# A change to a kernel

A Trainium2 kernel in Tile for eight cores. Each change is traced through the code before it is run; then its result is given, and at the end why.

## The inputs

From the reference program:

~~~python
kernel_name = 'mk_sandwich_d1_jaxref_r8_1c7572'
~~~

The reference program's inputs, by name, type and shape, before any split over the cores:

~~~text
L0_attn_hidden_states: bfloat16 [2, 1024, 128]
L0_attn_W_basis: bfloat16 [64, 128]
L0_attn_W_v: bfloat16 [128, 128]
L0_attn_b_v: bfloat16 [128]
L0_attn_W_o: bfloat16 [128, 128]
L0_attn_b_o: bfloat16 [128]
L0_ffn_gate_w: bfloat16 [64, 128]
L0_ffn_gate_bias: bfloat16 [64]
L0_ffn_Wg: bfloat16 [64, 88, 128]
L0_ffn_Wu: bfloat16 [64, 88, 128]
L0_ffn_Wd: bfloat16 [64, 128, 88]
L0_ffn_Sg: bfloat16 [176, 128]
L0_ffn_Su: bfloat16 [176, 128]
L0_ffn_Sd: bfloat16 [128, 176]
~~~

## The kernel

This version passes the check below.

~~~python
import concourse.bass as bass
from concourse import mybir
from concourse.kernels.custom_comms.operand import get_peer_info
from concourse.libnrt import ArmIdentity
BF = mybir.dt.bfloat16
F32 = mybir.dt.float32
ACT = mybir.ActivationFunctionType
ALU = mybir.AluOpType
AX = mybir.AxisListType
NEG = -1.0e30
EPS = 1e-5
ARMS = 512
EVAC = {1, 3, 5, 8, 10, 11, 13, 14, 16, 17, 19}
POOL_SU = {1, 3, 5}
POOL_R = {1, 3, 5, 7, 9, 11, 13, 15, 17, 19}
def input_shard_spec():
    return {"L0_attn_hidden_states": ("core_a", None, None)}
def kernel(tc, ins, outs):
    with tc.manual_schedule():
        _body(tc, tc.nc, ins, outs[0])
def _body(tc, nc, ins, out):
    x_d = ins["L0_attn_hidden_states"][0].rearrange("(f p n) c -> p f n c", f=2, p=128)
    wg_d = ins["L0_ffn_Wg"][:, :, :].rearrange("e i h -> (e i) h")
    wu_d = ins["L0_ffn_Wu"][:, :, :].rearrange("e i h -> (e i) h")
    wd_d = ins["L0_ffn_Wd"][:, :, :]
    with (
        tc.sbuf_pool(name="const", bufs=1) as cp,
        tc.sbuf_pool(name="work", bufs=1) as wp,
        tc.sbuf_pool(name="ffn", bufs=8) as fp,
        tc.psum_pool(name="ps", bufs=1) as ps,
    ):
        def bank(k, dt=F32, name="b"):
            return ps.tile([128, 512 if dt == F32 else 1024], dt, tag=f"b{k}", name=f"{name}_{k}")
        def wt(shape, dt, name):
            return wp.tile(shape, dt, name=name)
        def ct(shape, dt, name):
            return cp.tile(shape, dt, name=name)
        x_sb = ct([128, 2, 4, 128], BF, "x_sb")
        wb = ct([64, 128], BF, "wb")
        wo = ct([128, 128], BF, "wo")
        wv = ct([128, 128], BF, "wv")
        bv = ct([128, 1], BF, "bv")
        bo = ct([1, 128], BF, "bo")
        gw = ct([64, 128], BF, "gw")
        gb = ct([1, 64], BF, "gb")
        sd = ct([128, 176], BF, "sd")
        wgT = ct([128, 5632], BF, "wgT")
        wuT = ct([128, 5632], BF, "wuT")
        wd = ct([128, 128, 44], BF, "wd")
        sgT = ct([128, 176], BF, "sgT")
        suT = ct([128, 176], BF, "suT")
        zt = ct([128, 256], BF, "zt")
        nc.gpsimd.memset(zt[:], 0.0)
        nc.sync.dma_start(out=x_sb[:, 0], in_=x_d[:, 0])
        nc.scalar.dma_start(out=x_sb[:, 1], in_=x_d[:, 1])
        nc.sync.dma_start(out=wb[:], in_=ins["L0_attn_W_basis"][:, :])
        nc.sync.dma_start(out=wo[:], in_=ins["L0_attn_W_o"][:, :])
        nc.gpsimd.dma_start(out=wv[:], in_=ins["L0_attn_W_v"][:, :])
        nc.gpsimd.dma_start(out=bv[:], in_=ins["L0_attn_b_v"][:].rearrange("(p o) -> p o", o=1))
        nc.gpsimd.dma_start(out=bo[:], in_=ins["L0_attn_b_o"][:].rearrange("(o p) -> o p", o=1))
        nc.sync.dma_start_transpose(out=wgT[:], in_=wg_d)
        nc.sync.dma_start_transpose(out=wuT[:], in_=wu_d)
        nc.sync.dma_start(out=wd[0:128:2], in_=wd_d[:, :, 0:44])
        nc.sync.dma_start(out=wd[1:128:2], in_=wd_d[:, :, 44:88])
        nc.sync.dma_start(out=sd[:], in_=ins["L0_ffn_Sd"][:, :])
        nc.sync.dma_start_transpose(out=sgT[:], in_=ins["L0_ffn_Sg"][:, :])
        nc.sync.dma_start_transpose(out=suT[:], in_=ins["L0_ffn_Su"][:, :])
        j_ve = nc.vector.snap(nc.vector.partition_id() % 4)
        every = [ct([128, 8, 128], BF, f"every{b}") for b in range(2)]
        for b in range(2):
            nc.vector.memset(every[b][:], 0.0)
        epst = ct([128, 1], F32, "epst")
        nc.vector.memset(epst[:], EPS)
        ones = ct([128, 128], BF, "ones")
        nc.vector.memset(ones[:], 1.0)
        halft = ct([128, 1], F32, "halft")
        nc.vector.memset(halft[:], 0.5)
        mhalf = ct([128, 1], F32, "mhalf")
        nc.vector.memset(mhalf[:], -0.5)
        ones1 = ct([1, 128], BF, "ones1")
        nc.vector.memset(ones1[:], 1.0)
        vaug = ct([128, 8, 129], BF, "vaug")
        nc.vector.memset(vaug[:, :, 128:129], 1.0)
        scr = ct([128, 1], F32, "scr")
        nc.scalar.activation(scr[:], epst[:], ACT.Sqrt)
        m_pe = nc.tensor.snap((3 - nc.tensor.partition_id() % 4) * 128)
        ident = ct([128, 128], BF, "ident")
        nc.gpsimd.affine_select(
            out=ident[:], in_=ones[:], pattern=[[-1, 128]], compare_op=ALU.is_equal, fill=0.0,
            base=0, channel_multiplier=1,
        )
        ident32 = ct([128, 128], F32, "ident32")
        wq = ct([128, 7, 128], BF, "wq")
        for a, b, base in ((0, 4, 0), (4, 7, -1)):
            nc.gpsimd.affine_select(
                out=wq[:, a:b, :], in_=zt[:, 0:128].unsqueeze(1).to_broadcast([128, b - a, 128]),
                pattern=[[0, b - a], [-1, 128]], compare_op=ALU.is_ge, fill=NEG, base=base, channel_multiplier=1,
            )
        wq_f = wq[:].rearrange("p n q -> p (n q)")
        mq = wq_f[:, bass.ds(m_pe, 512)]
        nc.gpsimd.dma_start(out=gw[:], in_=ins["L0_ffn_gate_w"][:, :])
        pws = [bank(3)]
        def spin(k, n=256):
            for _ in range(k):
                nc.tensor.matmul(pws[0][:, 0:n], lhsT=zt[:, 0:128], rhs=zt[:, 0:n], start=True, stop=True)
        spin(8)
        pA = bank(1)
        nc.tensor.matmul(pA[:, 0:128], lhsT=wb[:], rhs=wb[:], start=True, stop=True)
        pT = bank(2, BF)
        nc.tensor.transpose(pT[:, 0:128], wo[:], ident[:])
        A_sb = ct([128, 128], BF, "A_sb")
        woT = ct([128, 128], BF, "woT")
        spin(5)
        xn = ct([128, 8, 128], BF, "xn")
        xnT = ct([128, 8, 128], BF, "xnT")
        xqT = ct([128, 256], BF, "xqT")
        xnT_flat = xnT[:].rearrange("p b q -> p (b q)")
        st = [wt([128, 4, 6], F32, f"st{f}") for f in range(2)]
        mv = [wt([128, 4, 2], F32, f"mv{f}") for f in range(2)]
        sdv = [wt([128, 4], F32, f"sdv{f}") for f in range(2)]
        rs = [wt([128, 4], F32, f"rs{f}") for f in range(2)]
        nmr = [wt([128, 4], F32, f"nmr{f}") for f in range(2)]
        def stats(f, n):
            nc.vector.bn_stats(st[f][:, n, :], x_sb[:, f, n, :])
        def aggr(f, n):
            nc.vector.bn_aggr(mv[f][:, n, :], st[f][:, n, :])
        def root(f):
            nc.scalar.activation(sdv[f][:], mv[f][:, :, 1], ACT.Sqrt, bias=epst[:])
        def recip(f):
            nc.vector.reciprocal(rs[f][:], sdv[f][:])
        def negmean(f):
            nc.vector.scalar_tensor_tensor(nmr[f][:], mv[f][:, :, 0], -1.0, rs[f][:], ALU.mult, ALU.mult)
        def norm(f, n, eng):
            o, i = xn[:, f * 4 + n, :], x_sb[:, f, n, :]
            if eng is nc.scalar:
                nc.scalar.activation(o, i, ACT.Identity, scale=rs[f][:, n : n + 1], bias=nmr[f][:, n : n + 1])
            else:
                eng.tensor_scalar(o, i, mv[f][:, n, 0:1], rs[f][:, n : n + 1], ALU.subtract, ALU.mult)
        def turn(f, px, tiles):
            for n in tiles:
                nc.tensor.transpose(px[:, n * 128 : (n + 1) * 128], xn[:, f * 4 + n, :], ident[:])
        cols = {}
        def col(name, b, n=1):
            if (name, b) not in cols:
                cols[name, b] = wt([128, n], F32, f"{name}{b}")
            return cols[name, b]
        xqs = [x_sb[:, b, bass.ds(j_ve, 1), :].rearrange("p o c -> p (o c)") for b in range(2)]
        def ln_x(b):
            nc.vector.tensor_scalar(col("x64", b, 128)[:], xqs[b], 1.0 / 64, None, ALU.mult)
        def ln_y(b):
            nc.vector.tensor_scalar(
                col("vx", b)[:], mv[b][:, bass.ds(j_ve, 1), 1:2].rearrange("p o c -> p (o c)"), EPS, None, ALU.add
            )
        dst0 = xnT[:, 0:4, :].rearrange("p b c -> p (b c)")
        dst1 = xnT[:, 4:8, :].rearrange("p b c -> p (b c)")
        qT = wt([128, 256], BF, "qT")
        M_sb = ct([128, 128], BF, "M_sb")
        bbc = ct([128, 128], F32, "bbc")
        for n in range(4):
            stats(0, n)
        for n in range(4):
            aggr(0, n)
        root(0)
        stats(1, 0)
        stats(1, 1)
        recip(0)
        norm(0, 3, nc.gpsimd)
        stats(1, 2)
        negmean(0)
        stats(1, 3)
        norm(0, 0, nc.scalar)
        nc.scalar.copy(woT[:], pT[:, 0:128])
        for n in range(4):
            aggr(1, n)
        root(1)
        norm(0, 1, nc.vector)
        norm(0, 2, nc.vector)
        nc.gpsimd.dma_start(out=gb[:], in_=ins["L0_ffn_gate_bias"][:].rearrange("(o p) -> o p", o=1))
        nc.scalar.copy(A_sb[:], pA[:, 0:128])
        px0 = bank(5, BF)
        turn(0, px0, (0, 3, 1, 2))
        pM = bank(4)
        nc.tensor.matmul(pM[:, 0:128], lhsT=wv[:], rhs=woT[:], start=True, stop=True)
        pB = bank(2)
        nc.tensor.matmul(pB[:, 0:128], lhsT=bv[:].to_broadcast([128, 128]), rhs=woT[:], start=True, stop=False)
        nc.tensor.matmul(pB[:, 0:128], lhsT=ones1[:], rhs=bo[:], start=False, stop=True)
        recip(1)
        norm(1, 3, nc.gpsimd)
        nc.gpsimd.tensor_copy(ident32[:], ident[:])
        for n in range(3):
            norm(1, n, nc.vector)
        nc.scalar.copy(dst0[:], px0[:, 0:512])
        nc.scalar.copy(M_sb[:], pM[:, 0:128])
        nc.scalar.copy(bbc[:], pB[:, 0:128])
        nc.vector.tensor_copy(xqT[:, 0:128], px0[:, bass.ds(j_ve * 128, 128)])
        pSA = bank(6)
        nc.tensor.matmul(pSA[:], lhsT=ident[:], rhs=mq, start=True, stop=False, skip_group_check=True)
        pSB1 = bank(3)
        nc.tensor.matmul(pSB1[:], lhsT=ident[:], rhs=mq, start=True, stop=False, skip_group_check=True)
        px1 = bank(1, BF)
        turn(1, px1, range(4))
        pQA = bank(4)
        nc.tensor.matmul(pQA[:, 0:128], lhsT=A_sb[:], rhs=xqT[:, 0:128], start=True, stop=True)
        nc.scalar.copy(qT[:, 0:128], pQA[:, 0:128])
        ln_x(0)
        nc.vector.tensor_copy(xqT[:, 128:256], px1[:, bass.ds(j_ve * 128, 128)])
        ln_y(0)
        ln_y(1)
        nc.scalar.copy(dst1[:], px1[:, 0:512])
        nc.scalar.activation(scr[:], epst[:], ACT.Exp)
        def keymask(pS):
            for n in range(4):
                nc.tensor.matmul(
                    pS[:, n * 128 : (n + 1) * 128], lhsT=wq_f[:, bass.ds(m_pe + n * 128, 128)], rhs=ident[:],
                    start=(n == 0), stop=False, skip_group_check=True,
                )
        def scores_t(pS, grp):
            f = 0 if grp < 2 else 1
            qh = 0 if grp == 0 else 1
            for n in range(4):
                nc.tensor.matmul(
                    pS[:, n * 128 : (n + 1) * 128], lhsT=xnT[:, f * 4 + n, :], rhs=qT[:, qh * 128 : (qh + 1) * 128],
                    start=(grp == 1 and n == 0), stop=False, skip_group_check=True,
                )
        def probs(grp, pS):
            qh = 0 if grp == 0 else 1
            nc.tensor.matmul(
                pS[:].rearrange("p (n q) -> p n q", n=4),
                lhsT=negm[:, qh : qh + 1].to_broadcast([128, 128]),
                rhs=ident[:].unsqueeze(1).to_broadcast([128, 4, 128]),
                start=False, stop=True, skip_group_check=True,
            )
        def expo(grp, pS):
            pe = wt([128, 4, 128], BF, f"pe{grp}")
            nc.scalar.activation(pe[:].rearrange("p n q -> p (n q)"), pS[:], ACT.Exp, scale=0.125)
            return pe
        def vproj(f, pV):
            for n in range(4):
                nc.tensor.matmul(
                    pV[:, n * 128 : (n + 1) * 128], lhsT=xnT[:, f * 4 + n, :], rhs=M_sb[:],
                    start=(n == 0), stop=(n == 3), skip_group_check=True,
                )
        def attend(pO, srcs, k, total):
            for pe, base in srcs:
                for n in range(4):
                    nc.tensor.matmul(
                        pO[:, 0:129], lhsT=pe[:, n, :], rhs=vaug[:, base + n, :],
                        start=(k == 0), stop=(k == total - 1),
                    )
                    k += 1
        negm = wt([128, 2], BF, "negm")
        gwc = ct([64, 128], F32, "gwc")
        gsum = wt([64, 2], F32, "gsum")
        mB = wt([128, 2], F32, "mB")
        pS0 = bank(0)
        pQB = bank(7)
        nc.tensor.matmul(pQB[:, 0:128], lhsT=A_sb[:], rhs=xqT[:, 128:256], start=True, stop=True)
        nc.tensor.matmul(pSA[:], lhsT=qT[:, 0:128], rhs=xnT_flat[:, 0:512], start=False, stop=True, skip_group_check=True)
        nc.vector.tensor_copy(qT[:, 128:256], pQB[:, 0:128])
        pSB0 = bank(5)
        nc.tensor.matmul(pSB0[:], lhsT=qT[:, 128:256], rhs=xnT_flat[:, 0:512], start=True, stop=True)
        keymask(pS0)
        nc.tensor.matmul(pSB1[:], lhsT=qT[:, 128:256], rhs=xnT_flat[:, 512:1024], start=False, stop=True, skip_group_check=True)
        pS2 = bank(4)
        keymask(pS2)
        nc.vector.tensor_reduce(negm[:, 0:1], pSA[:], AX.X, ALU.max, negate=True)
        nc.vector.tensor_reduce(mB[:, 0:1], pSB0[:], AX.X, ALU.max)
        nc.vector.tensor_reduce(mB[:, 1:2], pSB1[:], AX.X, ALU.max)
        nc.vector.tensor_reduce(negm[:, 1:2], mB[:], AX.X, ALU.max, negate=True)
        scores_t(pS0, 0)
        probs(0, pS0)
        pe0 = expo(0, pS0)
        pV = [bank(2), bank(6)]
        pS1 = bank(1)
        for f in range(2):
            vproj(f, pV[f])
            nc.vector.tensor_tensor(
                vaug[:, f * 4 : f * 4 + 4, 0:128], pV[f][:].rearrange("p (n c) -> p n c", n=4),
                bbc[:].unsqueeze(1).to_broadcast([128, 4, 128]), ALU.add,
            )
            if f == 0:
                scores_t(pS1, 1)
        nc.scalar.activation(gwc[:], gw[:], ACT.Copy, accum_out=gsum[:, 0:1])
        probs(1, pS1)
        pe1 = expo(1, pS1)
        scores_t(pS2, 2)
        probs(2, pS2)
        pe2 = expo(2, pS2)
        nc.scalar.mul(gsum[:, 1:2], gsum[:, 0:1], -1.0 / 256)
        nc.scalar.activation(gwc[:], gw[:], ACT.Identity, scale=0.5, bias=gsum[:, 1:2])
        nc.scalar.activation(scr[:], epst[:], ACT.Silu)
        pO = [bank(7, name="pO"), bank(3, name="pO")]
        attend(pO[0], [(pe0, 0)], 0, 4)
        ln_x(1)
        attend(pO[1], [(pe1, 0)], 0, 8)
        attend(pO[1], [(pe2, 4)], 4, 8)
        SE = float(EPS ** 0.5)
        hT = ct([128, 256], BF, "hT")
        hTl = ct([128, 256], BF, "hTl")
        x1 = [wt([128, 128], F32, f"x1{b}") for b in range(2)]
        hh = [wt([128, 128], BF, f"hh{b}") for b in range(2)]
        hl = [wt([128, 128], BF, f"hl{b}") for b in range(2)]
        h32 = [wt([128, 128], F32, f"h32{b}") for b in range(2)]
        w = [wt([128, 128], F32, f"w{b}") for b in range(2)]
        def ln_a(b):
            V = nc.vector
            V.bn_stats(col("st1", b, 6)[:], pO[b][:, 0:128])
            V.tensor_scalar(col("es", b)[:], pO[b][:, 128:129], SE, None, ALU.mult)
        def ln_b(b):
            V = nc.vector
            V.bn_aggr(col("mv1", b, 2)[:], col("st1", b, 6)[:])
        def ln_c(b):
            V = nc.vector
            V.scalar_tensor_tensor(
                col("ve1", b)[:], col("es", b)[:], col("es", b)[:], col("mv1", b, 2)[:, 1:2], ALU.mult, ALU.add
            )
            nc.gpsimd.tensor_tensor(col("sd1", b)[:], col("ve1", b)[:], halft[:], ALU.pow)
        def ln_u(b):
            V = nc.vector
            U, mu = pO[b][:, 0:128], col("mv1", b, 2)[:, 0:1]
            V.scalar_tensor_tensor(
                col("ux", b, 128)[:], U, mu, col("x64", b, 128)[:], ALU.subtract, ALU.mult, accum_out=col("cx", b)[:]
            )
        def ln_k(b):
            var = col("mv1", b, 2)[:, 1:2]
            nc.vector.scalar_tensor_tensor(
                col("k0", b)[:], col("ve1", b)[:], col("vx", b)[:], var, ALU.mult, ALU.add
            )
        def ln_v(b):
            nc.vector.scalar_tensor_tensor(
                col("ve2", b)[:], col("cx", b)[:], col("sd1", b)[:], col("k0", b)[:], ALU.mult, ALU.add
            )
            nc.gpsimd.tensor_tensor(col("r2", b)[:], col("ve2", b)[:], mhalf[:], ALU.pow)
        def ln_w(b):
            nc.vector.scalar_tensor_tensor(w[b][:], xqs[b], col("sd1", b)[:], pO[b][:, 0:128], ALU.mult, ALU.add)
        def ln_m(b):
            mx = mv[b][:, bass.ds(j_ve, 1), 0:1].rearrange("p o c -> p (o c)")
            nc.vector.scalar_tensor_tensor(
                col("m2", b)[:], mx, col("sd1", b)[:], col("mv1", b, 2)[:, 0:1], ALU.mult, ALU.add
            )
        def ln_r1(b):
            nc.vector.reciprocal(col("r1", b)[:], col("sd1", b)[:])
        def ln_h(b):
            nc.vector.tensor_scalar(hh[b][:], w[b][:], col("m2", b)[:], col("r2", b)[:], ALU.subtract, ALU.mult)
        def resid(b):
            nc.gpsimd.tensor_scalar(
                x1[b][:], w[b][:], col("mv1", b, 2)[:, 0:1], col("r1", b)[:], ALU.subtract, ALU.mult
            )
        def wide(n, name):
            return wt([128, 2, n], F32, name)
        th2, sc2 = wide(64, "th2"), wide(64, "sc2")
        rw = wt([128, 2, 64, 2], BF, "rw")
        def grp(t):
            return t[:].rearrange("p (g e) -> p g e", g=8)
        def route(b):
            V = nc.vector
            sf, sf2, mk, mr, wsel = (col(n, b, 64) for n in ("sf", "sf2", "mk", "mr", "wsel"))
            m1, m2, gs, t8, gm, v8 = (col(n, b, 8) for n in ("m1", "mm", "gs", "t8", "gm", "v8"))
            ws = col("ws", b)
            yield V.scalar_tensor_tensor(sf[:], th2[:, b, :], 0.5, gbias[:], ALU.mult, ALU.add)
            yield V.tensor_reduce(m1[:], grp(sf), AX.X, ALU.max)
            yield V.match_replace(sf2[:], m1[:], sf[:], NEG)
            yield V.tensor_reduce(m2[:], grp(sf2), AX.X, ALU.max)
            yield V.tensor_tensor(gs[:], m1[:], m2[:], ALU.add)
            yield V.max(t8[:], gs[:])
            yield V.tensor_tensor(gm[:], gs[:], t8[:, 3:4].to_broadcast([128, 8]), ALU.is_ge)
            yield V.tensor_tensor(grp(mk), grp(sf), gm[:].unsqueeze(2).to_broadcast([128, 8, 8]), ALU.mult)
            yield V.max(v8[:], mk[:])
            yield V.match_replace(mr[:], v8[:], mk[:], NEG)
            yield V.scalar_tensor_tensor(wsel[:], mr[:], 0.5 * NEG, sc2[:, b, :], ALU.is_le, ALU.mult, accum_out=ws[:])
            yield V.tensor_scalar(ws[:], ws[:], 1e-20, None, ALU.add)
            yield V.reciprocal(ws[:], ws[:])
            yield V.tensor_scalar(
                rw[:, b], wsel[:].unsqueeze(2).to_broadcast([128, 64, 2]), ws[:], 2.5, ALU.mult, ALU.mult
            )
        gbias = ct([128, 64], F32, "gbias")
        gwT = ct([128, 64], F32, "gwT")
        pG = bank(0)
        nc.tensor.matmul(pG[:, 0:64], lhsT=ones1[:], rhs=gb[:], start=True, stop=True)
        pT2 = bank(5)
        nc.tensor.transpose(pT2[:, 0:64], gwc[:], ident32[0:64, 0:64])
        nc.scalar.activation(gbias[:], pG[:, 0:64], ACT.Identity, bias=halft[:])
        nc.scalar.copy(gwT[:], pT2[:, 0:64])
        wT = ct([128, 2, 128], F32, "wT")
        pW = [bank(1), bank(4)]
        pL = [bank(0), bank(5)]
        pH = [bank(2, BF, "pH"), None]
        def turn_w(b):
            nc.tensor.transpose(pW[b][:, 0:128], w[b][:], ident32[:])
            nc.scalar.copy(wT[:, b, :], pW[b][:, 0:128])
        def logits(b):
            nc.tensor.matmul(pL[b][:, 0:64], lhsT=wT[:, b, :], rhs=gwT[:], start=True, stop=True)
        def tanh(b):
            nc.scalar.activation(th2[:, b, :], pL[b][:, 0:64], ACT.Tanh, scale=col("r2", b)[:])
        def turn_h(b):
            nc.tensor.transpose(pH[b][:, 0:128], hh[b][:], ident[:])
        def put_h(b):
            nc.vector.tensor_copy(hT[:, b * 128 : (b + 1) * 128], pH[b][:, 0:128])
        pws[0] = bank(6)
        spin(8)
        ln_a(0)
        ln_b(0)
        ln_c(0)
        ln_u(0)
        ln_a(1)
        ln_k(0)
        ln_b(1)
        ln_c(1)
        ln_v(0)
        ln_u(1)
        ln_k(1)
        ln_w(0)
        turn_w(0)
        ln_v(1)
        ln_w(1)
        spin(2)
        turn_w(1)
        logits(0)
        ln_m(0)
        ln_m(1)
        ln_h(0)
        turn_h(0)
        tanh(0)
        ln_h(1)
        ln_r1(0)
        ln_r1(1)
        put_h(0)
        pH[1] = bank(7, BF, "pH")
        turn_h(1)
        put_h(1)
        logits(1)
        tanh(1)
        for b in range(2):
            nc.gpsimd.tensor_scalar(sc2[:, b, :], th2[:, b, :], 0.5, 0.5, ALU.mult, ALU.add)
        ring = [0]
        def nxt():
            k = ring[0] % 6
            ring[0] += 1
            return k
        def gate_up(u):
            pg = bank(nxt(), name="pg")
            pu = bank(nxt(), name="pu")
            for pp, wT, sT in ((pg, wgT, sgT), (pu, wuT, suT)):
                for ci in range(2):
                    lhsT = wT[:, 2 * u + ci : 5632 : 44] if u < 22 else sT[:, ci * 48 : ci * 48 + 128]
                    nc.tensor.matmul(pp[:, ci * 256 : (ci + 1) * 256], lhsT=lhsT, rhs=hT[:], start=True, stop=True)
            s = fp.tile([128, 512], BF, name="s")
            h0 = wt([128, 512], BF, f"h0_{u}")
            nc.scalar.activation(s[:], pg[:], ACT.Silu)
            if u in EVAC:
                ub = fp.tile([128, 512], BF, name="ub")
                nc.scalar.copy(ub[:], pu[:])
                todo[u] = [(nc.gpsimd if u in POOL_SU else nc.vector, h0[:], s[:], ub[:])]
            else:
                todo[u] = [(nc.vector, h0[:], s[:], pu[:])]
            return h0
        todo = {}
        def mult(u):
            for eng, o, a, b in todo.pop(u):
                eng.tensor_tensor(o, a, b, ALU.mult)
        hids = {}
        def weigh(u):
            if u == 22:
                hids[u] = h0s[u]
                return
            hids[u] = wt([128, 512], BF, f"hid_{u}")
            eng = nc.gpsimd if u in POOL_R else nc.vector
            eng.tensor_tensor(
                hids[u][:].rearrange("p (a t) -> p a t", a=2), h0s[u][:].rearrange("p (a t) -> p a t", a=2), R2f, ALU.mult
            )
        h0s = {}
        def unit(u):
            h0s[u] = gate_up(u)
            mult(u)
        ring[0] = 3
        rts = [route(0), route(1)]
        def steps(seq):
            for b in seq:
                next(rts[b], None)
        resid(0)
        resid(1)
        h0s[0] = gate_up(0)
        steps((0, 0, 1, 0, 1, 0, 1, 0))
        mult(0)
        unit(1)
        steps((1, 0) * 4)
        unit(2)
        unit(3)
        steps((1, 0) * 4)
        unit(4)
        steps((1, 0, 1, 1, 1))
        unit(5)
        unit(6)
        h0s[7] = gate_up(7)
        PRE = 8
        pR = bank(7)
        for b in range(2):
            nc.tensor.matmul(
                pR[:, b * 128 : (b + 1) * 128], lhsT=rw[:, b].rearrange("p e f -> p (e f)"), rhs=ident[:],
                start=True, stop=True,
            )
        R2 = ct([128, 256], BF, "R2")
        nc.scalar.copy(R2[:], pR[:, 0:256])
        R2f = R2[:].unsqueeze(1).to_broadcast([128, 2, 256])
        weigh(1)
        weigh(0)
        mult(7)
        weigh(2)
        order = list(range(PRE, 23))
        full = list(range(21)) + [22, 21]
        po = []
        sdT = ct([128, 2, 128], BF, "sdT")
        def down(u, blks=(0, 1)):
            for blk in blks:
                for ci in range(2):
                    nc.tensor.matmul(
                        po[blk][:, 0:128],
                        lhsT=hids[u][:, ci * 256 + blk * 128 : ci * 256 + (blk + 1) * 128],
                        rhs=wd[:, :, 2 * u + ci] if u < 22 else sdT[:, ci, :],
                        start=(u == full[0] and ci == 0), stop=(u == full[-1] and ci == 1),
                    )
        nd = 0
        nw = 3
        for i, u in enumerate(order):
            if u == 15:
                pT3 = bank(nxt(), BF)
                nc.tensor.transpose(pT3[:, 0:128], sd[:, 0:128], ident[:])
                nc.tensor.transpose(pT3[:, 128:256], sd[:, 48:176], ident[:])
                nc.scalar.copy(sdT[:].rearrange("p a c -> p (a c)"), pT3[:, 0:256])
                nc.gpsimd.memset(sdT[0:64, 1, :], 0.0)
                nc.gpsimd.memset(sdT[64:80, 1, :], 0.0)
            h0s[u] = gate_up(u)
            if u == 22:
                mult(u)
            for _ in range(2):
                if nw < min(PRE + i, 22):
                    weigh(nw)
                    nw += 1
            if u < 22:
                mult(u)
            if i >= 1:
                if not po:
                    po.extend([bank(6, name="po"), bank(7, name="po")])
                for _ in range(1):
                    if nd < nw - 1 and nd < 18:
                        down(full[nd])
                        nd += 1
        while nw < 22:
            weigh(nw)
            nw += 1
        weigh(22)
        for u in full[nd:21]:
            down(u)
        for blk in range(2):
            for u in full[21:]:
                down(u, (blk,))
        ov = out[:, :, :].rearrange("b (f p n) c -> p f b (n c)", f=2, p=128)
        nc.scalar.activation(scr[:], epst[:], ACT.Sqrt)
        pbs = [po[b][:, 0:128] for b in range(2)]
        y = [col("y", b, 128) for b in range(2)]
        mine = [ct([128, 128], BF, f"mine{b}") for b in range(2)]
        def fin_s(b):
            nc.vector.bn_stats(col("stf", b, 6)[:], pbs[b])
        def fin_a(b):
            nc.vector.bn_aggr(col("mvf", b, 2)[:], col("stf", b, 6)[:])
            nc.scalar.activation(col("sdf", b)[:], col("mvf", b, 2)[:, 1:2], ACT.Sqrt, bias=epst[:])
        def fin_y(b):
            nc.vector.tensor_scalar(y[b][:], pbs[b], col("mvf", b, 2)[:, 0:1], None, ALU.subtract)
        def fin_r(b):
            nc.vector.reciprocal(col("rf", b)[:], col("sdf", b)[:])
        def fin_o(b):
            nc.vector.scalar_tensor_tensor(mine[b][:], y[b][:], col("rf", b)[:], x1[b][:], ALU.mult, ALU.add)
        fin_s(0)
        fin_a(0)
        fin_s(1)
        fin_y(0)
        fin_r(0)
        fin_a(1)
        fin_o(0)
        fin_y(1)
        fin_r(1)
        fin_o(1)
        place = {}
        for k in range(ARMS):
            a = ArmIdentity(k, n=ARMS)
            place[a.node_id_4, a.logical] = a.pa
        with tc.collective(replica_groups=[list(range(8))], shared_outs=[every[0][:], every[1][:]], sems=2) as cc:
            for arm in tc.SwitchCoreId([mybir.EngineType.Pool], n=ARMS):
                rank = arm.logical % 8
                first = arm.logical - rank
                to = place[arm.node_id_4, first]
                hop = get_peer_info(arm.pa, to)
                for b in range(2):
                    cc.remote_dma(
                        every[b][:, rank, :], mine[b][:], remote_sem=cc.sems[b], pid=hop.peer_pid,
                        routing_id=hop.peer_routing_id, dma_engine_mask=hop.peer_dma_mask,
                    )
                if rank == 0:
                    total = sum(
                        get_peer_info(place[arm.node_id_4, first + r], to).peer_dma_mask.bit_count() for r in range(8)
                    )
                    for b in range(2):
                        cc.wait_inc(cc.sems[b], total, acquire=[every[b][:]])
        for b in range(2):
            eng = nc.sync if b == 0 else nc.scalar
            eng.dma_start(out=ov[:, b], in_=every[b][:].rearrange("p (b n) c -> p b (n c)", b=2))
~~~

## The check

Each version is built for the chip and then run in the instruction-level simulator with its race detector on. The run must end, and the outputs must be finite and agree with the reference within bounds. A version can fail by a data race, a semaphore race, a deadlock, NaN or inf, wrong values, a read of memory that it has not written, or a refusal by the build. The simulator fills memory that was never written with NaN and refuses most reads of bytes that still belong to an earlier tile. Tile gives a tile its slot at its first write; tiles of one tag take their slots in the order in which the code first writes them, while other ready work may be reordered; a deadlock over slots is found when the kernel is built.

## Change 1, to the kernel above

~~~diff
--- before.py
+++ after.py
@@ -1,3 +1,4 @@
+from contextlib import ExitStack
 import concourse.bass as bass
 from concourse import mybir
 from concourse.kernels.custom_comms.operand import get_peer_info
@@ -10,9 +11,9 @@
 NEG = -1.0e30
 EPS = 1e-5
 ARMS = 512
-EVAC = {1, 3, 5, 8, 10, 11, 13, 14, 16, 17, 19}
-POOL_SU = {1, 3, 5}
-POOL_R = {1, 3, 5, 7, 9, 11, 13, 15, 17, 19}
+EVAC = {0, 2, 5, 7, 9}
+POOL_SU = {0, 2}
+POOL_R = {1, 3, 5, 7, 9}
 def input_shard_spec():
     return {"L0_attn_hidden_states": ("core_a", None, None)}
 def kernel(tc, ins, outs):
@@ -26,9 +27,10 @@
     with (
         tc.sbuf_pool(name="const", bufs=1) as cp,
         tc.sbuf_pool(name="work", bufs=1) as wp,
-        tc.sbuf_pool(name="ffn", bufs=8) as fp,
-        tc.psum_pool(name="ps", bufs=1) as ps,
+        ExitStack() as outer,
     ):
+        front = ExitStack()
+        ps = front.enter_context(tc.psum_pool(name="ps", bufs=1))
         def bank(k, dt=F32, name="b"):
             return ps.tile([128, 512 if dt == F32 else 1024], dt, tag=f"b{k}", name=f"{name}_{k}")
         def wt(shape, dt, name):
@@ -67,8 +69,6 @@
         nc.sync.dma_start_transpose(out=suT[:], in_=ins["L0_ffn_Su"][:, :])
         j_ve = nc.vector.snap(nc.vector.partition_id() % 4)
         every = [ct([128, 8, 128], BF, f"every{b}") for b in range(2)]
-        for b in range(2):
-            nc.vector.memset(every[b][:], 0.0)
         epst = ct([128, 1], F32, "epst")
         nc.vector.memset(epst[:], EPS)
         ones = ct([128, 128], BF, "ones")
@@ -187,6 +187,8 @@
         recip(1)
         norm(1, 3, nc.gpsimd)
         nc.gpsimd.tensor_copy(ident32[:], ident[:])
+        for b in range(2):
+            nc.gpsimd.memset(every[b][:], 0.0)
         for n in range(3):
             norm(1, n, nc.vector)
         nc.scalar.copy(dst0[:], px0[:, 0:512])
@@ -432,68 +434,105 @@
         tanh(1)
         for b in range(2):
             nc.gpsimd.tensor_scalar(sc2[:, b, :], th2[:, b, :], 0.5, 0.5, ALU.mult, ALU.add)
+        front.close()
+        ps2 = outer.enter_context(tc.psum_pool(name="ps2", bufs=1))
         ring = [0]
-        def nxt():
-            k = ring[0] % 6
+        def double():
+            k = ring[0] % 3
             ring[0] += 1
-            return k
-        def gate_up(u):
-            pg = bank(nxt(), name="pg")
-            pu = bank(nxt(), name="pu")
-            for pp, wT, sT in ((pg, wgT, sgT), (pu, wuT, suT)):
+            return ps2.tile([128, 1024], F32, tag=f"d{k}", name=f"d_{k}")
+        def single(k, dt=F32):
+            return ps2.tile([128, 512 if dt == F32 else 1024], dt, tag=f"s{k}", name=f"s_{k}")
+        def fill(pp, wT, sT, u, at):
+            for ci in range(2):
+                lhsT = wT[:, 2 * u + ci : 5632 : 44] if u < 22 else sT[:, ci * 48 : ci * 48 + 128]
+                o = at * 512 + ci * 256
+                nc.tensor.matmul(pp[:, o : o + 256], lhsT=lhsT, rhs=hT[:], start=True, stop=True)
+        def members(p):
+            return (2 * p, 2 * p + 1) if p < 11 else (22,)
+        def ft(p, name):
+            return wt([128, 512 * len(members(p))], BF, f"{name}_{p}")
+        gt, ut, st_, h0s, ubs, hids = {}, {}, {}, {}, {}, {}
+        def gate(p, halves=False):
+            gt[p] = double()
+            st_[p] = ft(p, "s")
+            n = 512 * len(members(p))
+            for a, u in enumerate(members(p)):
+                fill(gt[p], wgT, sgT, u, a)
+                if halves:
+                    nc.scalar.activation(
+                        st_[p][:, a * 512 : (a + 1) * 512], gt[p][:, a * 512 : (a + 1) * 512], ACT.Silu
+                    )
+            if not halves:
+                nc.scalar.activation(st_[p][:], gt[p][:, 0:n], ACT.Silu)
+        def up(p):
+            ut[p] = double()
+            for a, u in enumerate(members(p)):
+                fill(ut[p], wuT, suT, u, a)
+            if p in EVAC:
+                ubs[p] = ft(p, "ub")
+                nc.scalar.copy(ubs[p][:], ut[p][:, 0 : 512 * len(members(p))])
+        def mult(p):
+            n = 512 * len(members(p))
+            h0s[p] = ft(p, "h0")
+            eng = nc.gpsimd if p in POOL_SU else nc.vector
+            eng.tensor_tensor(h0s[p][:], st_[p][:], ubs[p][:] if p in EVAC else ut[p][:, 0:n], ALU.mult)
+            if p == 11:
+                hids[p] = h0s[p]
+        def weigh(p):
+            hids[p] = ft(p, "hid")
+            if p in POOL_R:
+                for a in range(2):
+                    sl = slice(a * 512, (a + 1) * 512)
+                    nc.gpsimd.tensor_tensor(
+                        hids[p][:, sl].rearrange("p (a t) -> p a t", a=2),
+                        h0s[p][:, sl].rearrange("p (a t) -> p a t", a=2), R2f[:, 0:2], ALU.mult,
+                    )
+            else:
+                nc.vector.tensor_tensor(
+                    hids[p][:].rearrange("p (a t) -> p a t", a=4), h0s[p][:].rearrange("p (a t) -> p a t", a=4),
+                    R2f, ALU.mult,
+                )
+        full = list(range(22)) + [22]
+        po = []
+        sdT = ct([128, 2, 128], BF, "sdT")
+        def down(u, blks=(0, 1)):
+            p, a = (u // 2, u % 2) if u < 22 else (11, 0)
+            for blk in blks:
                 for ci in range(2):
-                    lhsT = wT[:, 2 * u + ci : 5632 : 44] if u < 22 else sT[:, ci * 48 : ci * 48 + 128]
-                    nc.tensor.matmul(pp[:, ci * 256 : (ci + 1) * 256], lhsT=lhsT, rhs=hT[:], start=True, stop=True)
-            s = fp.tile([128, 512], BF, name="s")
-            h0 = wt([128, 512], BF, f"h0_{u}")
-            nc.scalar.activation(s[:], pg[:], ACT.Silu)
-            if u in EVAC:
-                ub = fp.tile([128, 512], BF, name="ub")
-                nc.scalar.copy(ub[:], pu[:])
-                todo[u] = [(nc.gpsimd if u in POOL_SU else nc.vector, h0[:], s[:], ub[:])]
-            else:
-                todo[u] = [(nc.vector, h0[:], s[:], pu[:])]
-            return h0
-        todo = {}
-        def mult(u):
-            for eng, o, a, b in todo.pop(u):
-                eng.tensor_tensor(o, a, b, ALU.mult)
-        hids = {}
-        def weigh(u):
-            if u == 22:
-                hids[u] = h0s[u]
-                return
-            hids[u] = wt([128, 512], BF, f"hid_{u}")
-            eng = nc.gpsimd if u in POOL_R else nc.vector
-            eng.tensor_tensor(
-                hids[u][:].rearrange("p (a t) -> p a t", a=2), h0s[u][:].rearrange("p (a t) -> p a t", a=2), R2f, ALU.mult
-            )
-        h0s = {}
-        def unit(u):
-            h0s[u] = gate_up(u)
-            mult(u)
-        ring[0] = 3
+                    o = a * 512 + ci * 256 + blk * 128
+                    nc.tensor.matmul(
+                        po[blk][:, 0:128], lhsT=hids[p][:, o : o + 128],
+                        rhs=wd[:, :, 2 * u + ci] if u < 22 else sdT[:, ci, :],
+                        start=(u == full[0] and ci == 0), stop=(u == full[-1] and ci == 1),
+                    )
+        nd = [0]
+        def downs(k):
+            for u in full[nd[0] : nd[0] + k]:
+                down(u)
+            nd[0] += k
         rts = [route(0), route(1)]
         def steps(seq):
             for b in seq:
                 next(rts[b], None)
+        gate(0, halves=True)
+        up(0)
+        steps((0, 0, 1, 0, 1, 0, 1, 0, 1, 0, 1, 0))
+        mult(0)
+        gate(1)
+        up(1)
         resid(0)
+        steps((1, 0, 1, 0))
+        mult(1)
+        gate(2)
+        up(2)
+        steps((1, 0) * 6 + (1, 1))
+        mult(2)
+        gate(3)
+        up(3)
+        mult(3)
         resid(1)
-        h0s[0] = gate_up(0)
-        steps((0, 0, 1, 0, 1, 0, 1, 0))
-        mult(0)
-        unit(1)
-        steps((1, 0) * 4)
-        unit(2)
-        unit(3)
-        steps((1, 0) * 4)
-        unit(4)
-        steps((1, 0, 1, 1, 1))
-        unit(5)
-        unit(6)
-        h0s[7] = gate_up(7)
-        PRE = 8
-        pR = bank(7)
+        pR = single(1)
         for b in range(2):
             nc.tensor.matmul(
                 pR[:, b * 128 : (b + 1) * 128], lhsT=rw[:, b].rearrange("p e f -> p (e f)"), rhs=ident[:],
@@ -501,58 +540,65 @@
             )
         R2 = ct([128, 256], BF, "R2")
         nc.scalar.copy(R2[:], pR[:, 0:256])
-        R2f = R2[:].unsqueeze(1).to_broadcast([128, 2, 256])
+        R2f = R2[:].unsqueeze(1).to_broadcast([128, 4, 256])
+        gate(4)
+        up(4)
         weigh(1)
         weigh(0)
+        mult(4)
+        gate(5)
+        up(5)
+        po.extend([single(0), single(1)])
+        weigh(2)
+        mult(5)
+        downs(2)
+        gate(6)
+        weigh(3)
+        downs(1)
+        up(6)
+        weigh(4)
+        mult(6)
+        downs(2)
+        gate(7)
+        weigh(5)
+        downs(1)
+        up(7)
         mult(7)
-        weigh(2)
-        order = list(range(PRE, 23))
-        full = list(range(21)) + [22, 21]
-        po = []
-        sdT = ct([128, 2, 128], BF, "sdT")
-        def down(u, blks=(0, 1)):
-            for blk in blks:
-                for ci in range(2):
-                    nc.tensor.matmul(
-                        po[blk][:, 0:128],
-                        lhsT=hids[u][:, ci * 256 + blk * 128 : ci * 256 + (blk + 1) * 128],
-                        rhs=wd[:, :, 2 * u + ci] if u < 22 else sdT[:, ci, :],
-                        start=(u == full[0] and ci == 0), stop=(u == full[-1] and ci == 1),
-                    )
-        nd = 0
-        nw = 3
-        for i, u in enumerate(order):
-            if u == 15:
-                pT3 = bank(nxt(), BF)
-                nc.tensor.transpose(pT3[:, 0:128], sd[:, 0:128], ident[:])
-                nc.tensor.transpose(pT3[:, 128:256], sd[:, 48:176], ident[:])
-                nc.scalar.copy(sdT[:].rearrange("p a c -> p (a c)"), pT3[:, 0:256])
-                nc.gpsimd.memset(sdT[0:64, 1, :], 0.0)
-                nc.gpsimd.memset(sdT[64:80, 1, :], 0.0)
-            h0s[u] = gate_up(u)
-            if u == 22:
-                mult(u)
-            for _ in range(2):
-                if nw < min(PRE + i, 22):
-                    weigh(nw)
-                    nw += 1
-            if u < 22:
-                mult(u)
-            if i >= 1:
-                if not po:
-                    po.extend([bank(6, name="po"), bank(7, name="po")])
-                for _ in range(1):
-                    if nd < nw - 1 and nd < 18:
-                        down(full[nd])
-                        nd += 1
-        while nw < 22:
-            weigh(nw)
-            nw += 1
-        weigh(22)
-        for u in full[nd:21]:
-            down(u)
+        downs(2)
+        gate(8)
+        weigh(6)
+        downs(1)
+        up(8)
+        mult(8)
+        downs(1)
+        gate(9)
+        weigh(7)
+        downs(1)
+        up(9)
+        mult(9)
+        downs(1)
+        gate(10)
+        weigh(8)
+        downs(1)
+        up(10)
+        mult(10)
+        pT3 = ps2.tile([128, 2048], BF, tag="d%d" % (ring[0] % 3), name="pT3")
+        ring[0] += 1
+        nc.tensor.transpose(pT3[:, 0:128], sd[:, 0:128], ident[:])
+        nc.tensor.transpose(pT3[:, 128:256], sd[:, 48:176], ident[:])
+        nc.scalar.copy(sdT[:].rearrange("p a c -> p (a c)"), pT3[:, 0:256])
+        nc.vector.memset(sdT[0:64, 1, :], 0.0)
+        nc.vector.memset(sdT[64:80, 1, :], 0.0)
+        gate(11)
+        weigh(9)
+        downs(1)
+        up(11)
+        mult(11)
+        weigh(10)
+        full = full[0 : nd[0]] + [u for u in full[nd[0] :] if u not in (20, 21)] + [20, 21]
+        downs(19 - nd[0])
         for blk in range(2):
-            for u in full[21:]:
+            for u in full[19:]:
                 down(u, (blk,))
         ov = out[:, :, :].rearrange("b (f p n) c -> p f b (n c)", f=2, p=128)
         nc.scalar.activation(scr[:], epst[:], ACT.Sqrt)
@@ -572,8 +618,8 @@
             nc.vector.scalar_tensor_tensor(mine[b][:], y[b][:], col("rf", b)[:], x1[b][:], ALU.mult, ALU.add)
         fin_s(0)
         fin_a(0)
+        fin_y(0)
         fin_s(1)
-        fin_y(0)
         fin_r(0)
         fin_a(1)
         fin_o(0)
~~~

### Trace

1. The hunks, in order.
 - Import of `ExitStack`. `EVAC`, `POOL_SU` and `POOL_R` become pair indices.
 - Pool `ffn` goes. `ps` is entered through `front`, and `outer` is opened.
 - The `every` memsets move from Vector to GpSimd, after the `ident32` copy.
 - `front.close()`, then pool `ps2` with two-bank tags d0..d2 and one-bank tags s0, s1.
 - Unit code becomes pair code: `gate`, `up`, `mult`, `weigh`, `down`, `downs`. The route steps and `resid` are regrouped.
 - `R2f` widens to [128, 4, 256], the main sequence is unrolled by hand, and `pT3` takes a d tag.
 - The `sdT` memsets move to Vector, and `full` is reordered late.
 - `fin_y(0)` goes ahead of `fin_s(1)`.

2. The `every` memsets: can a remote write land first? The only remote writers are the `cc.remote_dma` calls at the end, and `every` is named in `shared_outs`. The memsets stay ahead of the collective in the trace and sit on Pool, the engine that runs its arms. A bf16 SBUF memset is legal on GpSimd. Nothing between the old and new place reads `every`, so that move closes.

3. PSUM space. `ps` used eight one-bank tags and is closed before `ps2` opens. In `ps2` a `[128, 1024]` F32 tile is 4096 B, two banks: 3 × 2 + 2 = 8 banks, or 16 KiB, exactly the partition. `pT3` is 2048 bf16 = 4096 B, equal to its tag. Does any later line touch an old bank? `route` reads `th2`, `sc2`, `gbias`; `resid` reads `w`, `mv1`, `r1`; all are SBUF. The last old readers, such as `tanh(1)` and `put_h(1)`, precede the close, so new tiles can be ordered behind their releases.

4. SBUF space. Old: `ffn` 16 × 1024 = 16384 B, h0 23552 B, hid 22528 B. New: s 23552, ub 5 × 2048 = 10240, h0 23552, hid 11 × 2048 = 22528. Growth is 79872 − 62464 = 17408 B. The large constants (three weights at 11264, x, every, xn, xnT and so on) come to roughly 55 KB, and the remaining work tiles to some 15 KB. The total near 150 KB is far below the 208 KiB the Trainium skill gives as usable in its SBUF notes.

5. Matmul shapes. `o = at * 512 + ci * 256` gives 0, 256, 512, 768, so every 256-column output stays within one 2 KiB bank. Two `start=True` groups share a bank at disjoint columns; does the second damage the first? The first is already complete, and the Trainium skill's PSUM page says `first_mm` clears bits, not data. With `halves=True`, ACT reads the first bank while PE fills the second, which are different banks. Reading 1024 columns in one ACT or Vector instruction spans two banks; the skill's advanced-details page states that trn2 allows reading several banks with one instruction.

6. The d ring, tag = call number mod 3. gate0 d0, up0 d1, gate1 d2, up1 d0, gate2 d1, up2 d2, gate3 d0. Does each refill follow the old reader in the trace? up1 needs gate0's Silu: earlier. gate2 needs the `ubs[0]` copy: earlier, since 0 is in `EVAC`. gate3 needs `mult(1)` reading `ut[1]`: written before `gate(3)`. Middle: gate5 on d1 needs `mult(3)`, gate6 on d0 needs `mult(4)`, gate8 on d1 needs `mult(6)`, gate10 on d2 needs `mult(8)`; all come earlier. Last: call 22 is `pT3` on d1, behind the `ubs[9]` copy; gate11 on d2 behind gate10's Silu; up11 on d0 behind `mult(10)`. No slot waits on a later line.

7. Singles. `pR` takes s1 and is read by the `R2` copy before `po.extend([single(0), single(1)])`. The first write of `po` is in the later `downs(2)`, so s1 passes on after its reader.

8. Route counts. Each generator has 14 yields. First call: b0 seven, b1 five. `(1, 0, 1, 0)`: 9 and 7. `(1, 0) * 6 + (1, 1)`: 15 and 15. The fifteenth `next` returns the default None. Both halves of `rw` are therefore issued before the `pR` matmuls read them.

9. Engine legality. `POOL_SU` {0, 2} lies inside `EVAC`, so GpSimd reads `ubs`, never PSUM. GpSimd `weigh` uses SBUF `h0s` and `R2`. Vector `mult` has one PSUM and one SBUF input. Shapes: [128, 1024] viewed as [128, 4, 256] against `R2f`; the Pool halves [128, 2, 256] against `R2f[:, 0:2]`. Pair 11 has 512 columns and is not weighed; `mult(11)` sets `hids[11]`.

10. `down` order. Running totals of `nd`: 2, 3, 5, 6, 8, 9, 10, 11, 12, 13, 14. Are the hids present? u=0,1 after `weigh(0)`; u=2 after `weigh(1)`; u=3,4 with pairs 1 and 2 weighed; u=5 pair 2; u=6,7 pair 3; u=8,9 pair 4; u=10,11 pair 5; u=12,13 pair 6. Each weigh follows its own mult. Then `full` becomes 0..13, 14..19, 22, 20, 21 (23 entries). `downs(5)` runs 14..18, on pairs 7, 8 and 9, all weighed. The last loop runs 19, 22, 20, 21 per block.

11. Flags: does an early `stop` arise from the old `full[-1]`, which is 22? No down of 22 occurs before the reassignment. `full` is one closure cell of `_body`, so `down` then sees 21 as the last. Start falls once, at u=0, ci=0, in each `po` bank. Every unit is added exactly once.

12. `sdT`. ACT copies both halves, then Vector zeros partitions 0–63 and 64–79 of half 1, before `down(22)`. It is the same 80 overlapping rows, with tile dependencies ordering copy, memset and matmul.

13. Tail. `fin_y(0)` needs `mvf0`, written by `fin_a(0)` ahead of it; swapping it with `fin_s(1)` removes no producer. PE finishes block 1 in bank s1 while Vector reads s0. `x1` comes from both `resid` calls, long before `fin_o`.

14. Weighing. The riskiest new access is the refill of a d slot still read directly by Vector, such as gate10 over `ut[8]`; `mult(8)` ahead of `gate(10)` closes it. The closing of `ps` midway leaves some reliance on pool handover. No fault was met, so the forecast is that the version passes.

Verdict before the run: it passes the check (chance of passing: 87 in 100).

### Result

The version passed the check.

## Why change 1 passed

A near version read memory that it had not written, or went out of bounds:

~~~text
concourse.bass_interp.WorkerFailure: Worker process crashed during simulation: 1 (exit code 1), 2 (exit code 1), 3 (exit code 1), 4 (exit code 1), 5 (exit code 1), 6 (exit code 1), 7 (exit code 1), 8 (exit code 1)
Worker 1 raised RuntimeError: Attempt to read data for sbuf tensor rw_365 (id: 70) accessed memory that's uninitialized
(The other workers' errors are in this exception's `raised`, and on stderr.)
~~~

From that version to this one:

~~~diff
--- before.py
+++ after.py
@@ -527,5 +527,5 @@
         gate(2)
         up(2)
-        steps((1, 0) * 6)
+        steps((1, 0) * 6 + (1, 1))
         mult(2)
         gate(3)
~~~

The place most easily broken is the hand-regrouped `steps` calls. `route` issues an instruction only when `next` reaches its `yield`, and there are fourteen; the last writes `rw[:, b]`. The first call, `steps((0, 0, 1, 0, 1, 0, 1, 0, 1, 0, 1, 0))`, gives block 0 seven and block 1 five. `steps((1, 0, 1, 0))` makes nine and seven. `steps((1, 0) * 6 + (1, 1))` makes fifteen and fifteen; the surplus call returns the default `None`. Both halves of `rw` are therefore traced before the `pR` matmuls take `rw[:, b]` as `lhsT`.

The near version had `steps((1, 0) * 6)`: fifteen for block 0 but only thirteen for block 1, which stopped at `V.reciprocal(ws[:], ws[:])`. `rw[:, 1]` was never written, no other line advances `rts[1]`, and the run reported a read of uninitialized `rw_365`. The two files differ only in `(1, 1)`, of which the first extra step for block 1 is the one needed. The rule, that a generator body runs only as far as it is advanced, comes from the code; the message confirms what is lost. The PSUM reuse also holds: each refill of a d tag follows the old tile's reader in the code, as `gate(10)` follows `mult(8)`.

On a chip. No chip run of this version is shown, and a pass in the simulator leaves that open.

The trace in hindsight. The forecast was right. Step 8 decided it: seven and five, nine and seven, fifteen and fifteen all recount, against fourteen yields. Step 9 is false in part: "Vector `mult` has one PSUM and one SBUF input". Pairs 5, 7 and 9 are in `EVAC` but not in `POOL_SU`, so there Vector reads `st_` and `ubs`, both in SBUF; the form is legal all the same. Step 14 placed the greatest risk in the d refills, whereas the near run shows it at step 8. Step 2's argument about remote writes rested on this core's trace and on `shared_outs`, and step 3 and 14 on the handover from `ps` to `ps2`; for both the result settles only the checker's view.

To carry over. When a change regroups hand-interleaved `next` calls on generators that emit instructions, total the calls per generator and compare with its yields, before the first read of what the last yield writes.
